# A change to a kernel

A Trainium2 kernel in raw Bass. Each change is traced through the code before it is run; then its result is given, and at the end why.

## The inputs

From the reference program:

~~~python
kernel_name = 'mk_dlrm_tower_d1_rec_r8_0ed058'
~~~

The reference program's inputs, by name, type and shape:

~~~text
dense_ctx: float32 [1024, 16]
ids: int32 [1024, 40]
tbl_0: float32 [12500, 16]
tbl_1: float32 [1000, 16]
tbl_2: float32 [1250, 16]
tbl_3: float32 [1000, 16]
tbl_4: float32 [12500, 16]
tbl_5: float32 [12500, 16]
tbl_6: float32 [12500, 16]
tbl_7: float32 [1000, 16]
tbl_8: float32 [1000, 16]
tbl_9: float32 [12500, 16]
tbl_10: float32 [1250, 16]
tbl_11: float32 [1250, 16]
tbl_12: float32 [1000, 16]
tbl_13: float32 [1000, 16]
tbl_14: float32 [1000, 16]
tbl_15: float32 [125000, 16]
tbl_16: float32 [125000, 16]
tbl_17: float32 [1000, 16]
tbl_18: float32 [1250, 16]
tbl_19: float32 [1000, 16]
tbl_20: float32 [1000, 16]
tbl_21: float32 [125000, 16]
tbl_22: float32 [125000, 16]
tbl_23: float32 [1250, 16]
tbl_24: float32 [12500, 16]
tbl_25: float32 [1000, 16]
tbl_26: float32 [1000, 16]
tbl_27: float32 [12500, 16]
tbl_28: float32 [12500, 16]
tbl_29: float32 [1250, 16]
tbl_30: float32 [1250, 16]
tbl_31: float32 [12500, 16]
tbl_32: float32 [1250, 16]
tbl_33: float32 [12500, 16]
tbl_34: float32 [125000, 16]
tbl_35: float32 [1250, 16]
tbl_36: float32 [12500, 16]
tbl_37: float32 [125000, 16]
tbl_38: float32 [125000, 16]
tbl_39: float32 [125000, 16]
W_top1: float32 [400, 512]
b_top1: float32 [512]
W_top2: float32 [512, 256]
b_top2: float32 [256]
W_top3: float32 [256, 1]
L0_rec_k0: float32 [128, 40, 40]
L0_rec_k1: float32 [128, 128, 40]
L0_rec_k2: float32 [128, 128, 40]
~~~

## The kernel

This version passes the check below. Parts that the changes do not touch are left out, as marked.

~~~python
from contextlib import ExitStack
import numpy as np
import concourse.bass as bass
from concourse import mybir
B, M, D, H = 1024, 40, 16, 128
TILE_B, GROUP_B, CHUNK_B = 128, 32, 8
TILES = B // TILE_B
GROUPS = TILE_B // GROUP_B
CHUNKS = GROUP_B // CHUNK_B
TILE_CHUNKS = GROUPS * CHUNKS
NG = GROUP_B * D
NC = CHUNK_B * D
BANK_M = 512 // H
STEPS = M // BANK_M
GSTEPS = STEPS * CHUNKS
DVE_STEPS = (0, 3, 5, 8)
ACT_STEPS = (1, 2, 4, 6, 7, 9)
NDVE, NACT = len(DVE_STEPS), len(ACT_STEPS)
SUMMED = NACT - 1
STTS = NDVE * BANK_M
ADDS = SUMMED - 1
RING = 5
REP = 3
PR = REP * M
BLOCKS = (M // 2 + 1) // REP
SLOTS = 4
GM = M + 1
TABLES = M
PARTIALS = BANK_M + 2 + BANK_M
CREDIT_STT = 2 * BANK_M
CREDIT_ACT = 2
CREDIT_ADD = 3
CREDIT_ONE = 1
def build(nc, ids, tables, ident_in, mask_in, k0a_in, k0b_in, k1_in, k2_in, w1_in, w1d_in,
          b1_in, w2_in, b2_in, w3_in, dense_in, out):
    f32, f32r, i32 = mybir.dt.float32, mybir.dt.float32r, mybir.dt.int32
    ALU, ACT, AX = mybir.AluOpType, mybir.ActivationFunctionType, mybir.AxisListType
    ctx = ExitStack()
    with ctx:
        def sb(name, shape, dt=f32):
            return ctx.enter_context(nc.sbuf_tensor(name, shape, dt))
        def sem(name):
            return ctx.enter_context(nc.semaphore(name))
        idx = sb("idx", [TILE_B, M], i32)
        rows = sb("rows", [TILE_B, M, D])
        ident = sb("ident", [128, 128])
# ... lines 47 to 51 left out
        k2 = sb("k2", [H, M, H])
        b1 = sb("b1", [128, 4])
        b2 = sb("b2", [128, 2])
        w3 = sb("w3", [128, 2])
        e = sb("e", [M, TILE_B, D])
        eT = sb("eT", [128, TILE_CHUNKS, M])
        eTg = sb("eTg", [128, 2, CHUNKS, M])
        eRep = sb("eRep", [PR, NG])
        prod = sb("prod", [PR, SLOTS, NG])
# ... lines 61 to 64 left out
        scaled = sb("scaled", [128, 4, BANK_M * H])
        part = sb("part", [128, 2, PARTIALS, H])
        x2 = sb("x2", [128, 2, H])
        eBlk = sb("eBlk", [128, 2, CHUNKS, CHUNK_B, GM])
        G = sb("G", [H, 2, GM, TILE_B])
        z1 = sb("z1", [H, B])
        z2 = sb("z2", [H, B])
        z3 = sb("z3", [H, B])
        z3p = sb("z3p", [H, 3, TILE_B])
        y = sb("y", [1, B])
        Gflat = G[:, :, :, :].rearrange("p a m b -> p (a m b)")
        k1raw = Gflat[:, 0:M * H]
        w0a = Gflat[0:PR, M * H:M * H + BLOCKS * H]
        w0b = Gflat[0:PR, M * H + BLOCKS * H:M * H + 2 * BLOCKS * H]
        tail = G[:, 0, :, :].rearrange("p m b -> p (m b)")
        w1 = tail[:, 0:3 * 512].rearrange("p (k n) -> p k n", k=3)
        w2 = tail[:, 3 * 512:5 * 512].rearrange("p (k n) -> p k n", k=4)
        w1d = tail[0:D, 5 * 512:6 * 512]
        dense = tail[0:D, 6 * 512:8 * 512]
        h1 = scaled
        h2 = part[:, :, :, :].rearrange("p s a h -> p (s a h)")[:, 0:2 * 512].rearrange(
            "p (c n) -> p c n", c=2)
        def bank(name):
            return ctx.enter_context(nc.psum_tensor(name, [128, 512], f32))
        Y = [bank(f"Y{i}") for i in range(RING)]
        pP = bank("pP")
        pX1, pG = bank("pX1"), bank("pG")
        e2 = nc.dram_tensor("e2", (2 * M, B * D), f32, kind="Internal").ap()
        idx_in, consts_in, w0_in, k1_loaded, tail_in = map(
            sem, ("idx_in", "consts_in", "w0_in", "k1_loaded", "tail_in"))
        gathered = sem("gathered")
        w0_sum = sem("w0_sum")
        w0_high = sem("w0_high")
        k_ready = sem("k_ready")
        prep_ps = sem("prep_ps")
        e_copied = sem("e_copied")
        e_stored = sem("e_stored")
        eT_ready = sem("eT_ready")
        rep_in = sem("rep_in")
        shift_in = [sem("shift_in01"), sem("shift_in23")]
# ... lines 105 to 112 left out
        stt_done = sem("stt_done")
        act_done = sem("act_done")
# ... lines 115 to 119 left out
        g_copied = sem("g_copied")
        z3_ps = sem("z3_ps")
        z3_copied = sem("z3_copied")
        z3_ready = sem("z3_ready")
        z2_ready = sem("z2_ready")
        blk_clear = sem("blk_clear")
        mlp_ps = sem("mlp_ps")
        mlp_act = sem("mlp_act")
        stored = sem("stored")
        block = ctx.enter_context(nc.Block())
        PRODUCT_AT = [3 + 7 * j // 2 for j in range(BLOCKS)]
        HIGH, LOW, ADD = 2, 3, 8
        PREP_AT = (0, 6, 12, 18, 24, 30)
        Z3_AT = ((0, 24), (0, 34), (1, 4))
        Z3_M = (0, 13, 26, M)
        def wait_bank_free(pe, S, s):
            c, i = divmod(s - RING, STEPS)
            C = S * CHUNKS + c
            if i in DVE_STEPS:
                pe.wait_ge(stt_done, BANK_M * (NDVE * C + DVE_STEPS.index(i) + 1) + CREDIT_STT)
            else:
                pe.wait_ge(act_done, NACT * C + ACT_STEPS.index(i) + 1 + CREDIT_ACT)
        def group_count(T, g):
            return T * (GROUPS // 2) + g // 2 + 1
        def in_steps(bank_work, others):
            for s in range(GSTEPS):
                for at, what in others:
# ... lines 147 to 152 left out
        def all_tiles(eng, tile):
            tile(0, True, False)
            with eng.Fori(1, TILES - 1) as t:
                tile(t, False, False)
            tile(TILES - 1, False, True)
        @block.sync
        def _(sp):
            sp.dma_start(idx[:, :], ids[0:TILE_B, :]).then_inc(idx_in, 16)
            sp.dma_start(ident[:, :], ident_in).then_inc(consts_in, 16)
            sp.dma_start(mask[:, :], mask_in).then_inc(consts_in, 16)
            sp.dma_start(w0a, k0a_in).then_inc(w0_in, 16)
            sp.dma_start(w0b, k0b_in).then_inc(w0_in, 16)
            sp.dma_start(k1raw, k1_in).then_inc(k1_loaded, 16)
            sp.dma_start(k2[:, :, :], k2_in).then_inc(tail_in, 16)
            sp.dma_start(b1[:, :], b1_in).then_inc(tail_in, 16)
            sp.dma_start(b2[:, :], b2_in).then_inc(tail_in, 16)
            sp.dma_start(w3[:, :], w3_in).then_inc(tail_in, 16)
            def store_e(T):
                sp.wait_ge(e_copied, 4 * (T + 1))
                for i in range(2):
                    sp.dma_start(e2[i * M:(i + 1) * M, bass.ds(T * TILE_B * D, TILE_B * D)],
                                 e[:, :, :].rearrange("m b d -> m (b d)")).then_inc(e_stored, 16)
            def shifted(S, j0, n):
                cols = bass.ds(S * NG, NG)
                for j in range(j0, j0 + n):
                    for r in range(REP):
                        at = REP * j + r
                        sp.dma_start(prod[r * M:(r + 1) * M, j % SLOTS, :],
                                     e2[at:at + M, cols]).then_inc(shift_in[j0 % SLOTS // 2], 16)
            def first_blocks(S):
                if not (isinstance(S, int) and S == 0):
                    sp.wait_ge(prod_ready, BLOCKS * S)
                for r in range(REP):
                    sp.dma_start(eRep[r * M:(r + 1) * M, :], e2[0:M, bass.ds(S * NG, NG)]
                                 ).then_inc(rep_in, 16)
                if not (isinstance(S, int) and S == 0):
                    sp.wait_ge(prodL_ready, BLOCKS * S - 1)
                shifted(S, 0, 2)
                if not (isinstance(S, int) and S == 0):
                    sp.wait_ge(prodL_ready, BLOCKS * S)
                shifted(S, 2, 2)
            def last_blocks(S):
                sp.wait_ge(prodL_ready, BLOCKS * S + 2)
                shifted(S, 4, 2)
                sp.wait_ge(prodL_ready, BLOCKS * S + 3)
                shifted(S, 6, 1)
            def next_indices(T):
                sp.wait_ge(prep_ps, 6 * (T - 1) + 4)
                sp.dma_start(idx[:, :], ids[bass.ds(T * TILE_B, TILE_B), :]).then_inc(idx_in, 16)
            def scalars_of(T, g):
                S = T * GROUPS + g
                if g == 0:
                    sp.wait_ge(eT_ready, 2 * (T + 1))
                if not (isinstance(T, int) and S < 2):
                    sp.wait_ge(stt_done, STTS * CHUNKS * (S - 1) + CREDIT_STT)
                    sp.wait_ge(act_done, NACT * CHUNKS * (S - 1) + CREDIT_ACT)
                    sp.wait_ge(g_ps, CHUNKS * (S - 1) + CREDIT_ONE)
                src = eT[:, g * CHUNKS:(g + 1) * CHUNKS, :]
                sp.dma_start(eTg[:, g % 2, :, :], src).then_inc(eTg_in[g % 2], 16)
                for b in range(CHUNK_B):
                    n = slice(b * D, (b + 1) * D)
                    sp.dma_start(eBlk[n, g % 2, :, b, 0:M],
                                 eT[n, g * CHUNKS:(g + 1) * CHUNKS, :]).then_inc(eBlk_in[g % 2], 16)
            def group(T, g, nxt, after, store, indices):
                S = T * GROUPS + g
                if nxt:
                    last_blocks(S + 1)
                    scalars_of(T + (g + 1) // GROUPS, (g + 1) % GROUPS)
                if store:
                    store_e(T + 1)
                    sp.wait_ge(e_stored, 32 * (T + 2))
                if indices:
                    next_indices(T + 2)
                if after:
                    first_blocks(S + 2)
            def tile(T, prepare, indices, last):
                for g in range(GROUPS):
                    group(T, g, not (last and g == GROUPS - 1), not (last and g >= GROUPS - 2),
                          g == 2 and prepare, g == 2 and indices)
            next_indices(1)
            store_e(0)
            sp.wait_ge(e_stored, 32)
            first_blocks(0)
            sp.wait_ge(blk_clear, 3)
            scalars_of(0, 0)
            last_blocks(0)
            first_blocks(1)
            tile(0, True, True, False)
            with sp.Fori(1, TILES - 2) as T:
                tile(T, True, True, False)
            tile(TILES - 2, True, False, False)
            tile(TILES - 1, False, False, True)
            sp.wait_ge(z3_copied, 3 * (TILES - 1))
            sp.wait_ge(z2_ready, TILES - 1)
            sp.dma_start(w1, w1_in).then_inc(tail_in, 16)
            sp.dma_start(w1d, w1d_in).then_inc(tail_in, 16)
            sp.dma_start(w2, w2_in).then_inc(tail_in, 16)
            sp.dma_start(dense, dense_in).then_inc(tail_in, 16)
            sp.wait_ge(mlp_act, 14)
            sp.dma_start(out.rearrange("b one -> one b"), y[:, :]).then_inc(stored, 16)
            sp.wait_ge(stored, 16)
        @block.gpsimd
        def _(pool):
            pool.sem_inc(add_done, CREDIT_ADD)
            def gather(f):
                pool.indirect_dma_start(rows[:, f, :], None, tables[f],
                                        bass.IndirectOffsetOnAxis(idx[:, f:f + 1], 0)
                                        ).then_inc(gathered, 16)
            pool.wait_ge(idx_in, 16)
            for f in range(TABLES):
                gather(f)
            pool.memset(eBlk[:, :, :, :, :], 0.0).then_inc(blk_clear, 1)
            pool.wait_ge(blk_clear, 1)
            pool.wait_ge(consts_in, 32)
            for slot in range(2):
                pool.tensor_copy(eBlk[:, slot, :, :, M],
# ... lines 269 to 279 left out
            def tile(T, gather_next, gather_after):
                for ch in range(TILE_CHUNKS):
                    C = T * TILE_CHUNKS + ch
                    acc = part[:, ch % 2, 0:BANK_M, :].rearrange("p a h -> p (a h)")
                    due = list(fields.get(ch, ())) if (gather_after if ch >= early
                                                       else gather_next) else []
                    if ch == early and due:
                        pool.wait_ge(idx_in, 16 * (T + 3))
                    for i in range(1, SUMMED):
                        k = ch * SUMMED + i
                        pool.wait_ge(act_done, NACT * C + i + 1 + CREDIT_ACT)
                        if i == 1:
                            pool.wait_ge(x2_ready, C)
                            a, b_ = scaled[:, (k - 1) % 4, :], scaled[:, k % 4, :]
                        else:
                            pool.wait_ge(add_done, ADDS * C + (i - 1) + CREDIT_ADD)
                            a, b_ = acc, scaled[:, k % 4, :]
                        pool.tensor_tensor(acc, a, b_, ALU.add).then_inc(add_done, 1)
                        if due and i < 4:
                            gather(due.pop(0))
# ... lines 300 to 309 left out
        def _(dve):
# ... lines 311 to 319 left out
            dve.tensor_tensor(k1L[:, :], k1raw, k1H[:, :].bitcast(f32),
                              ALU.subtract).then_inc(k_ready, 1)
            def product(S, j):
                n = 2 * REP * 16
                if j == 0:
                    dve.wait_ge(rep_in, REP * 16 * (S + 1))
                if j % 2 == 0:
                    pair = j % SLOTS // 2
                    per_group = (4 if pair == 0 else 3) * REP * 16
                    dve.wait_ge(shift_in[pair], per_group * S + (n if j < SLOTS else per_group))
                p = prod[:, j % SLOTS, :]
                dve.tensor_tensor(p, p, eRep[:, :], ALU.mult).then_inc(prod_ready, 1)
            def product_l(S, j):
                dve.wait_ge(prodH_ready, BLOCKS * S + j + 1)
# ... lines 334 to 358 left out
            def group(T, g, nxt, prep, first, zero):
                S = T * GROUPS + g
                def bank_work(s):
                    c, i = divmod(s, STEPS)
                    if i not in DVE_STEPS:
                        return
                    C = S * CHUNKS + c
                    k = DVE_STEPS.index(i)
                    if s == 0:
                        dve.wait_ge(eTg_in[g % 2], 16 * group_count(T, g))
                    if k == 0:
                        dve.wait_ge(x2_ready, C)
                    dve.wait_ge(y_dve, NDVE * C + k + 1)
                    for q in range(BANK_M):
                        u = k * BANK_M + q
                        scalar = eTg[:, g % 2, c, i * BANK_M + q:i * BANK_M + q + 1]
                        y_q = Y[s % RING][:, q * H:(q + 1) * H]
                        acc = part[:, c % 2, BANK_M + u % 2, :]
                        if u < 2:
                            dve.tensor_scalar(acc, y_q, scalar, None,
                                              ALU.mult).then_inc(stt_done, 1)
                        else:
                            dve.wait_ge(stt_done, STTS * C + u - 1 + CREDIT_STT)
                            dve.scalar_tensor_tensor(acc, y_q, scalar, acc, ALU.mult,
                                                     ALU.add).then_inc(stt_done, 1)
# ... lines 384 to 396 left out
            def tile(T, first, last):
                for g in range(GROUPS):
                    end = g == GROUPS - 1
                    group(T, g, not (last and end), g == 2 and not last, first and g == 0, first)
# ... lines 401 to 405 left out
            x_low(0, 0)
            all_tiles(dve, tile)
            sum_x2(TILES * TILE_CHUNKS - 1, 1)
            sum_z3(TILES - 1)
        @block.scalar
        def _(act):
            act.sem_inc(act_done, CREDIT_ACT)
            act.preload_act_table(ACT.Relu)
            act.wait_ge(w0_sum, 1)
            act.activation(w0H[:, :, :].rearrange("p j h -> p (j h)"), w0a,
                           ACT.Copy).then_inc(w0_high, 1)
            act.wait_ge(k1_loaded, 16)
            act.activation(k1H[:, :], k1raw, ACT.Copy).then_inc(w0_high, 1)
            def prep_e(T, r):
                act.wait_ge(prep_ps, 6 * T + r + 1)
                if r == 0 and not (isinstance(T, int) and T == 0):
                    act.wait_ge(e_stored, 32 * T)
                src = pP[0:M, :].rearrange("m (d b) -> m b d", d=4)
                act.activation(e[:, :, 4 * r:4 * r + 4], src, ACT.Copy).then_inc(e_copied, 1)
            def prep_eT(T, r):
                act.wait_ge(prep_ps, 6 * T + 4 + r + 1)
                if r == 0 and not (isinstance(T, int) and T == 0):
                    act.wait_ge(eTg_in[1], 16 * (GROUPS // 2) * T)
                    act.wait_ge(eBlk_in[0], 16 * CHUNK_B * (GROUPS // 2) * T)
                    act.wait_ge(eBlk_in[1], 16 * CHUNK_B * (GROUPS // 2) * T)
                half = TILE_CHUNKS // 2
                act.activation(eT[:, r * half:(r + 1) * half, :].rearrange("n c m -> n (c m)"),
                               pP[:, 0:half * M], ACT.Copy).then_inc(eT_ready, 1)
            def product_h(S, j):
                act.wait_ge(prod_ready, BLOCKS * S + j + 1)
                act.wait_ge(prod_used, BLOCKS * S + max(j - 1, 0))
                act.activation(prodH[:, j % 2, :], prod[:, j % SLOTS, :],
                               ACT.Copy).then_inc(prodH_ready, 1)
            def x_high(S, part_):
                lo, hi = ((0, 3 * NC), (3 * NC, NG))[part_]
                act.wait_ge(prod_used, BLOCKS * (S + 1))
                act.activation(xH[:, lo:hi], pX1[:, lo:hi], ACT.Copy).then_inc(xH_ready, 1)
            def copy_G(C, T, ch):
                act.wait_ge(g_ps, C + 1 + CREDIT_ONE)
                dst = G[:, bass.ds(T % 2, 1), :, ch * CHUNK_B:(ch + 1) * CHUNK_B]
                act.activation(dst.rearrange("h one m b -> h (one b) m"),
                               pG[:, 0:CHUNK_B * GM].rearrange("h (b m) -> h b m", m=GM),
                               ACT.Copy).then_inc(g_copied, 1)
            def copy_z2(T):
                act.wait_ge(g_copied, TILE_CHUNKS * (T + 1))
                act.activation(z2[:, bass.ds(T * TILE_B, TILE_B)],
                               G[:, bass.ds(T % 2, 1), M, :].rearrange("h one b -> h (one b)"),
                               ACT.Copy).then_inc(z2_ready, 1)
            def copy_z3(T, w):
                act.wait_ge(z3_ps, 3 * T + w + 1)
                if w == 0 and not (isinstance(T, int) and T == 0):
                    act.wait_ge(z3_ready, T)
                act.activation(z3p[:, w, :], pG[:, 0:TILE_B], ACT.Copy).then_inc(z3_copied, 1)
            def group(T, g, nxt, prep, first, zero):
                S = T * GROUPS + g
                def bank_work(s):
                    c, i = divmod(s, STEPS)
                    if i not in ACT_STEPS:
                        return
                    C = S * CHUNKS + c
                    k = ACT_STEPS.index(i)
                    if s == ACT_STEPS[0]:
                        act.wait_ge(eTg_in[g % 2], 16 * group_count(T, g))
                    if k < SUMMED:
                        act.wait_ge(add_done, ADDS * C + k)
                        dst = scaled[:, (c * SUMMED + k) % 4, :]
                    else:
                        act.wait_ge(x2_ready, C)
                        dst = part[:, c % 2, BANK_M + 2:PARTIALS, :].rearrange("n a h -> n (a h)")
                    act.wait_ge(y_act, NACT * C + k + 1)
                    for q in range(BANK_M):
                        a = act.activation(dst[:, q * H:(q + 1) * H],
                                           Y[s % RING][:, q * H:(q + 1) * H], ACT.Copy,
                                           scale=eTg[:, g % 2, c, i * BANK_M + q:i * BANK_M + q + 1])
                    a.then_inc(act_done, 1)
# ... lines 481 to 493 left out
                        others.append((PREP_AT[r] + 3, lambda r=r: prep_e(T + 1, r)))
                    for r in range(2):
                        others.append((PREP_AT[4 + r] + 3, lambda r=r: prep_eT(T + 1, r)))
                if nxt:
                    for j, at in enumerate(PRODUCT_AT):
                        others.append((at + HIGH, lambda j=j: product_h(S + 1, j)))
                    others.append((34, lambda: x_high(S + 1, 0)))
                in_steps(bank_work, others)
            def tile(T, first, last):
                for g in range(GROUPS):
                    end = g == GROUPS - 1
                    group(T, g, not (last and end), g == 2 and not last, first and g == 0, first)
            for r in range(4):
                prep_e(0, r)
            prep_eT(0, 0)
            prep_eT(0, 1)
            for j in range(BLOCKS):
                product_h(0, j)
            x_high(0, 0)
            all_tiles(act, tile)
            for ch in range(TILE_CHUNKS - 2, TILE_CHUNKS):
                copy_G((TILES - 1) * TILE_CHUNKS + ch, TILES - 1, ch)
            copy_z2(TILES - 1)
            for w in range(3):
                copy_z3(TILES - 1, w)
            act.wait_ge(tail_in, 64)
            n = 0
            banks = [Y[0], Y[1], Y[2], Y[3]]
            for half in range(2):
                for o in range(4):
                    n += 1
                    act.wait_ge(mlp_ps, n)
                    act.activation(h1[:, o, :], banks[(n - 1) % 4][:, :], ACT.Relu,
                                   bias=b1[:, o:o + 1]).then_inc(mlp_act, 1)
                for o in range(2):
                    n += 1
                    act.wait_ge(mlp_ps, n)
                    act.activation(h2[:, o, :], banks[(n - 1) % 4][:, :], ACT.Relu,
                                   bias=b2[:, o:o + 1]).then_inc(mlp_act, 1)
                n += 1
                act.wait_ge(mlp_ps, n)
                act.activation(y[:, half * 512:(half + 1) * 512], banks[(n - 1) % 4][0:1, :],
                               ACT.Copy).then_inc(mlp_act, 1)
        @block.tensor
        def _(pe):
            pe.sem_inc(g_ps, CREDIT_ONE)
            def prep(T, r):
                if r == 0:
                    pe.wait_ge(gathered, 16 * TABLES * (T + 1))
                    if not (isinstance(T, int) and T == 0):
                        pe.wait_ge(eT_ready, 2 * T)
                elif r < 5:
                    pe.wait_ge(e_copied, 4 * T + r)
                else:
                    pe.wait_ge(eT_ready, 2 * T + 1)
                if r < 4:
                    for q in range(4):
                        a = pe.matmul(pP[0:M, q * TILE_B:(q + 1) * TILE_B], rows[:, :, 4 * r + q],
                                      ident[:, :], start=True, stop=True)
                else:
                    half = TILE_CHUNKS // 2
                    for q in range(half):
                        c = (r - 4) * half + q
                        a = pe.matmul(pP[:, q * M:(q + 1) * M],
                                      e[:, c * CHUNK_B:(c + 1) * CHUNK_B, :].rearrange(
                                          "m b d -> m (b d)"),
                                      ident[0:M, 0:M], start=True, stop=True)
                a.then_inc(prep_ps, 1)
            def add_block(S, j):
                pe.wait_ge(prodL_ready, BLOCKS * S + j + 1)
                if j == 0:
                    pe.wait_ge(xL_ready, 2 * S)
                pe.matmul(pX1[:, :], w0H[:, j, :], prodH[:, j % 2, :], start=j == 0, stop=False)
                pe.matmul(pX1[:, :], w0L[:, j, :], prodH[:, j % 2, :], start=False, stop=False)
                pe.matmul(pX1[:, :], w0H[:, j, :], prodL[:, j % 2, :], start=False,
                          stop=j == BLOCKS - 1).then_inc(prod_used, 1)
            def make_G(C, T, ch):
# ... lines 571 to 581 left out
                pe.matmul(pG[:, 0:CHUNK_B * GM], x2[:, slot, :],
                          eBlk[:, g % 2, c, :, :].rearrange("n b m -> n (b m)"), start=True,
                          stop=True).then_inc(g_ps, 1)
            def z3_part(T, w, m0, m1, more=0):
                if m0 == Z3_M[w]:
                    pe.wait_ge(g_copied, TILE_CHUNKS * (T + 1) + more)
                for m in range(m0, m1):
                    a = pe.matmul(pG[:, 0:TILE_B], k2[:, m, :],
                                  G[:, bass.ds(T % 2, 1), m, :].rearrange("h one b -> h (one b)"),
                                  start=m == Z3_M[w], stop=m == Z3_M[w + 1] - 1)
                if m1 == Z3_M[w + 1]:
                    a.then_inc(z3_ps, 1)
            def group(T, g, nxt, prep_next, first, zero):
                S = T * GROUPS + g
                def bank_work(s):
                    c, i = divmod(s, STEPS)
                    if s == 0:
                        pe.wait_ge(xL_ready, 2 * S + 1)
                    if s == 3 * STEPS:
                        pe.wait_ge(xL_ready, 2 * S + 2)
                    if not (first and s < RING):
                        wait_bank_free(pe, S, s)
                    x, w = slice(c * NC, (c + 1) * NC), slice(i * 512, (i + 1) * 512)
                    pe.matmul(Y[s % RING][:, :], xH[:, x], k1H[:, w], start=True, stop=False)
                    pe.matmul(Y[s % RING][:, :], xH[:, x], k1L[:, w], start=False, stop=False)
                    pe.matmul(Y[s % RING][:, :], xL[:, x], k1H[:, w], start=False,
                              stop=True).then_inc(y_dve if i in DVE_STEPS else y_act, 1)
# ... lines 609 to 620 left out
                if prep_next:
                    for r, at in enumerate(PREP_AT):
                        others.append((at, lambda r=r: prep(T + 1, r)))
                if nxt:
                    for j, at in enumerate(PRODUCT_AT):
                        others.append((at + ADD, lambda j=j: add_block(S + 1, j)))
                in_steps(bank_work, others)
            def tile(T, first, last):
                for g in range(GROUPS):
                    end = g == GROUPS - 1
                    group(T, g, not (last and end), g == 2 and not last, first and g == 0, first)
            pe.wait_ge(consts_in, 32)
            for r in range(6):
                prep(0, r)
            pe.wait_ge(k_ready, 1)
            for j in range(BLOCKS):
                add_block(0, j)
            pe.wait_ge(k_ready, 2)
            all_tiles(pe, tile)
            for ch in range(TILE_CHUNKS - 2, TILE_CHUNKS):
                make_G((TILES - 1) * TILE_CHUNKS + ch, TILES - 1, ch)
            for w in range(3):
                if w:
                    pe.wait_ge(z3_copied, 3 * (TILES - 1) + w)
                z3_part(TILES - 1, w, Z3_M[w], Z3_M[w + 1])
            pe.wait_ge(tail_in, 128)
            pe.wait_ge(z3_ready, TILES)
            pe.wait_ge(z2_ready, TILES)
            pe.wait_ge(stt_done, STTS * TILES * TILE_CHUNKS + CREDIT_STT)
            pe.wait_ge(act_done, NACT * TILES * TILE_CHUNKS + CREDIT_ACT)
            n = 0
            for half in range(2):
                b = slice(half * 512, (half + 1) * 512)
                done = 7 * half
                for o in range(4):
                    oc = slice(o * 128, (o + 1) * 128)
                    ps = Y[n % 4]
                    if n >= 4:
                        pe.wait_ge(mlp_act, n - 3)
                    pe.matmul(ps[:, :], w1[:, 0, oc], z1[:, b], start=True, stop=False)
                    pe.matmul(ps[:, :], w1[:, 1, oc], z2[:, b], start=False, stop=False)
                    pe.matmul(ps[:, :], w1[:, 2, oc], z3[:, b], start=False, stop=False)
                    pe.matmul(ps[:, :], w1d[:, oc], dense[:, b], start=False,
                              stop=True).then_inc(mlp_ps, 1)
                    n += 1
                for o in range(2):
                    pe.wait_ge(mlp_act, done + 4)
                    for k in range(4):
                        a = pe.matmul(Y[n % 4][:, :], w2[:, k, o * 128:(o + 1) * 128],
                                      h1[:, k, :], start=k == 0, stop=k == 3)
                    a.then_inc(mlp_ps, 1)
                    n += 1
                pe.wait_ge(mlp_act, done + 6)
                for k in range(2):
                    a = pe.matmul(Y[n % 4][0:1, :], w3[:, k:k + 1], h2[:, k, :],
                                  start=k == 0, stop=k == 1)
                a.then_inc(mlp_ps, 1)
                n += 1
def _constants():
    mask = (np.arange(128)[:, None] // D == np.arange(CHUNK_B)[None, :]).astype(np.float32)
    return np.eye(128, dtype=np.float32), mask
def kernel(**inputs):
# ... lines 683 to 685 left out
    ident, mask = _constants()
# ... lines 687 to 713 left out
    aps = {k: nc.dram_tensor(k, v.shape, mybir.dt.from_np(v.dtype), kind="ExternalInput").ap()
           for k, v in arrays.items()}
    out = nc.dram_tensor("out", (B, 1), mybir.dt.float32, kind="ExternalOutput").ap()
# ... lines 717 to 723 left out
~~~

## The check

Each version is built for the chip and then run in the instruction-level simulator with its race detector on. The run must end, and the outputs must be finite and agree with the reference within bounds. A version can fail by a data race, a semaphore race, a deadlock, NaN or inf, wrong values, a read of memory that it has not written, or a refusal by the build. The simulator fills memory that was never written with NaN and refuses most reads of bytes that still belong to an earlier tile.

## Change 1, to the kernel above

~~~diff
--- before.py
+++ after.py
@@ -27,6 +27,10 @@
 GM = M + 1
 TABLES = M
 PARTIALS = BANK_M + 2 + BANK_M
+PIECE = 256
+PIECES = ((0, 256), (256, 512), (512, 768), (768, 896), (896, 1024))
+OUTPUTS = 7
+BESIDE = OUTPUTS * (len(PIECES) - 1)
 CREDIT_STT = 2 * BANK_M
 CREDIT_ACT = 2
 CREDIT_ADD = 3
@@ -52,8 +56,14 @@
         k2 = sb("k2", [H, M, H])
         b1 = sb("b1", [128, 4])
         b2 = sb("b2", [128, 2])
+        w1 = sb("w1", [128, 3, 512])
+        w2 = sb("w2", [128, 4, 256])
         w3 = sb("w3", [128, 2])
-        e = sb("e", [M, TILE_B, D])
+        packed = sb("packed", [128, TILE_B * D])
+        e = packed[0:M, :].rearrange("m (b d) -> m b d", d=D)
+        dense = packed[64:64 + D, 0:B]
+        w1d = packed[64:64 + D, B:B + 512]
+        y = packed[96:97, 0:B]
         eT = sb("eT", [128, TILE_CHUNKS, M])
         eTg = sb("eTg", [128, 2, CHUNKS, M])
         eRep = sb("eRep", [PR, NG])
@@ -71,33 +81,29 @@
         z2 = sb("z2", [H, B])
         z3 = sb("z3", [H, B])
         z3p = sb("z3p", [H, 3, TILE_B])
-        y = sb("y", [1, B])
+        h1 = sb("h1", [128, 4, PIECE])
+        h2 = sb("h2", [128, 2, PIECE])
         Gflat = G[:, :, :, :].rearrange("p a m b -> p (a m b)")
         k1raw = Gflat[:, 0:M * H]
         w0a = Gflat[0:PR, M * H:M * H + BLOCKS * H]
         w0b = Gflat[0:PR, M * H + BLOCKS * H:M * H + 2 * BLOCKS * H]
-        tail = G[:, 0, :, :].rearrange("p m b -> p (m b)")
-        w1 = tail[:, 0:3 * 512].rearrange("p (k n) -> p k n", k=3)
-        w2 = tail[:, 3 * 512:5 * 512].rearrange("p (k n) -> p k n", k=4)
-        w1d = tail[0:D, 5 * 512:6 * 512]
-        dense = tail[0:D, 6 * 512:8 * 512]
-        h1 = scaled
-        h2 = part[:, :, :, :].rearrange("p s a h -> p (s a h)")[:, 0:2 * 512].rearrange(
-            "p (c n) -> p c n", c=2)
         def bank(name):
             return ctx.enter_context(nc.psum_tensor(name, [128, 512], f32))
         Y = [bank(f"Y{i}") for i in range(RING)]
         pP = bank("pP")
         pX1, pG = bank("pX1"), bank("pG")
+        FIRST_PREP = (Y[0], Y[1], Y[2], Y[3], Y[4], pP)
         e2 = nc.dram_tensor("e2", (2 * M, B * D), f32, kind="Internal").ap()
         idx_in, consts_in, w0_in, k1_loaded, tail_in = map(
             sem, ("idx_in", "consts_in", "w0_in", "k1_loaded", "tail_in"))
         gathered = sem("gathered")
+        gather_near = sem("gather_near")
         w0_sum = sem("w0_sum")
         w0_high = sem("w0_high")
         k_ready = sem("k_ready")
         prep_ps = sem("prep_ps")
         e_copied = sem("e_copied")
+        e_first = sem("e_first")
         e_stored = sem("e_stored")
         eT_ready = sem("eT_ready")
         rep_in = sem("rep_in")
@@ -129,9 +135,12 @@
         block = ctx.enter_context(nc.Block())
         PRODUCT_AT = [3 + 7 * j // 2 for j in range(BLOCKS)]
         HIGH, LOW, ADD = 2, 3, 8
-        PREP_AT = (0, 6, 12, 18, 24, 30)
+        PREP_AT = (5, 9, 13, 17, 22, 27)
         Z3_AT = ((0, 24), (0, 34), (1, 4))
         Z3_M = (0, 13, 26, M)
+        DENSE_AT = [2 + 56 * n // 10 for n in range(BESIDE)]
+        def dense_bank(n):
+            return pP if n < BESIDE else Y[n % RING]
         def wait_bank_free(pe, S, s):
             c, i = divmod(s - RING, STEPS)
             C = S * CHUNKS + c
@@ -169,26 +178,29 @@
             sp.dma_start(w3[:, :], w3_in).then_inc(tail_in, 16)
             def store_e(T):
                 sp.wait_ge(e_copied, 4 * (T + 1))
-                for i in range(2):
-                    sp.dma_start(e2[i * M:(i + 1) * M, bass.ds(T * TILE_B * D, TILE_B * D)],
-                                 e[:, :, :].rearrange("m b d -> m (b d)")).then_inc(e_stored, 16)
+                for b0, b1_, done in ((0, GROUP_B, e_first), (GROUP_B, TILE_B, e_stored)):
+                    n = (b1_ - b0) * D
+                    src = e[:, b0:b1_, :].rearrange("m b d -> m (b d)")
+                    dst = e2[:, bass.ds(T * TILE_B * D + b0 * D, n)]
+                    for i in range(2):
+                        sp.dma_start(dst[i * M:(i + 1) * M, :], src).then_inc(done, 16)
+            def from_e2(S, row, *pattern):
+                base = e2[row:row + 1, bass.ds(S * NG, NG)]
+                return bass.AP(base.tensor, base.offset,
+                               [(rows_ * B * D, n) for rows_, n in pattern] + [(1, NG)])
             def shifted(S, j0, n):
-                cols = bass.ds(S * NG, NG)
                 for j in range(j0, j0 + n):
-                    for r in range(REP):
-                        at = REP * j + r
-                        sp.dma_start(prod[r * M:(r + 1) * M, j % SLOTS, :],
-                                     e2[at:at + M, cols]).then_inc(shift_in[j0 % SLOTS // 2], 16)
+                    sp.dma_start(prod[:, j % SLOTS, :], from_e2(S, REP * j, (1, REP), (1, M))
+                                 ).then_inc(shift_in[j0 % SLOTS // 2], 16)
             def first_blocks(S):
-                if not (isinstance(S, int) and S == 0):
+                later = not (isinstance(S, int) and S == 0)
+                if later:
                     sp.wait_ge(prod_ready, BLOCKS * S)
-                for r in range(REP):
-                    sp.dma_start(eRep[r * M:(r + 1) * M, :], e2[0:M, bass.ds(S * NG, NG)]
-                                 ).then_inc(rep_in, 16)
-                if not (isinstance(S, int) and S == 0):
+                sp.dma_start(eRep[:, :], from_e2(S, 0, (0, REP), (1, M))).then_inc(rep_in, 16)
+                if later:
                     sp.wait_ge(prodL_ready, BLOCKS * S - 1)
                 shifted(S, 0, 2)
-                if not (isinstance(S, int) and S == 0):
+                if later:
                     sp.wait_ge(prodL_ready, BLOCKS * S)
                 shifted(S, 2, 2)
             def last_blocks(S):
@@ -220,6 +232,7 @@
                     scalars_of(T + (g + 1) // GROUPS, (g + 1) % GROUPS)
                 if store:
                     store_e(T + 1)
+                    sp.wait_ge(e_first, 32 * (T + 2))
                     sp.wait_ge(e_stored, 32 * (T + 2))
                 if indices:
                     next_indices(T + 2)
@@ -231,24 +244,24 @@
                           g == 2 and prepare, g == 2 and indices)
             next_indices(1)
             store_e(0)
-            sp.wait_ge(e_stored, 32)
+            sp.wait_ge(e_first, 32)
             first_blocks(0)
+            last_blocks(0)
             sp.wait_ge(blk_clear, 3)
             scalars_of(0, 0)
-            last_blocks(0)
+            sp.dma_start(w1[:, :, :], w1_in).then_inc(tail_in, 16)
+            sp.dma_start(w1d[:, :], w1d_in).then_inc(tail_in, 16)
+            sp.dma_start(w2[:, :, :], w2_in).then_inc(tail_in, 16)
+            sp.dma_start(dense[:, :], dense_in).then_inc(tail_in, 16)
+            sp.wait_ge(e_stored, 32)
             first_blocks(1)
             tile(0, True, True, False)
             with sp.Fori(1, TILES - 2) as T:
                 tile(T, True, True, False)
             tile(TILES - 2, True, False, False)
             tile(TILES - 1, False, False, True)
-            sp.wait_ge(z3_copied, 3 * (TILES - 1))
-            sp.wait_ge(z2_ready, TILES - 1)
-            sp.dma_start(w1, w1_in).then_inc(tail_in, 16)
-            sp.dma_start(w1d, w1d_in).then_inc(tail_in, 16)
-            sp.dma_start(w2, w2_in).then_inc(tail_in, 16)
-            sp.dma_start(dense, dense_in).then_inc(tail_in, 16)
-            sp.wait_ge(mlp_act, 14)
+            sp.wait_ge(tail_in, 128)
+            sp.wait_ge(mlp_act, OUTPUTS * len(PIECES))
             sp.dma_start(out.rearrange("b one -> one b"), y[:, :]).then_inc(stored, 16)
             sp.wait_ge(stored, 16)
         @block.gpsimd
@@ -261,6 +274,8 @@
             pool.wait_ge(idx_in, 16)
             for f in range(TABLES):
                 gather(f)
+                if f == TABLES - 4:
+                    pool.sem_inc(gather_near, 1)
             pool.memset(eBlk[:, :, :, :, :], 0.0).then_inc(blk_clear, 1)
             pool.wait_ge(blk_clear, 1)
             pool.wait_ge(consts_in, 32)
@@ -320,13 +335,12 @@
             dve.tensor_tensor(k1L[:, :], k1raw, k1H[:, :].bitcast(f32),
                               ALU.subtract).then_inc(k_ready, 1)
             def product(S, j):
-                n = 2 * REP * 16
                 if j == 0:
-                    dve.wait_ge(rep_in, REP * 16 * (S + 1))
+                    dve.wait_ge(rep_in, 16 * (S + 1))
                 if j % 2 == 0:
-                    pair = j % SLOTS // 2
-                    per_group = (4 if pair == 0 else 3) * REP * 16
-                    dve.wait_ge(shift_in[pair], per_group * S + (n if j < SLOTS else per_group))
+                    per_group = 64 if j % SLOTS == 0 else 48
+                    dve.wait_ge(shift_in[j % SLOTS // 2],
+                                per_group * S + (32 if j < SLOTS else per_group))
                 p = prod[:, j % SLOTS, :]
                 dve.tensor_tensor(p, p, eRep[:, :], ALU.mult).then_inc(prod_ready, 1)
             def product_l(S, j):
@@ -406,7 +420,6 @@
             x_low(0, 0)
             all_tiles(dve, tile)
             sum_x2(TILES * TILE_CHUNKS - 1, 1)
-            sum_z3(TILES - 1)
         @block.scalar
         def _(act):
             act.sem_inc(act_done, CREDIT_ACT)
@@ -416,13 +429,14 @@
                            ACT.Copy).then_inc(w0_high, 1)
             act.wait_ge(k1_loaded, 16)
             act.activation(k1H[:, :], k1raw, ACT.Copy).then_inc(w0_high, 1)
-            def prep_e(T, r):
+            def prep_e(T, r, bank=pP):
                 act.wait_ge(prep_ps, 6 * T + r + 1)
                 if r == 0 and not (isinstance(T, int) and T == 0):
+                    act.wait_ge(e_first, 32 * T)
                     act.wait_ge(e_stored, 32 * T)
-                src = pP[0:M, :].rearrange("m (d b) -> m b d", d=4)
+                src = bank[0:M, :].rearrange("m (d b) -> m b d", d=4)
                 act.activation(e[:, :, 4 * r:4 * r + 4], src, ACT.Copy).then_inc(e_copied, 1)
-            def prep_eT(T, r):
+            def prep_eT(T, r, bank=pP):
                 act.wait_ge(prep_ps, 6 * T + 4 + r + 1)
                 if r == 0 and not (isinstance(T, int) and T == 0):
                     act.wait_ge(eTg_in[1], 16 * (GROUPS // 2) * T)
@@ -430,7 +444,7 @@
                     act.wait_ge(eBlk_in[1], 16 * CHUNK_B * (GROUPS // 2) * T)
                 half = TILE_CHUNKS // 2
                 act.activation(eT[:, r * half:(r + 1) * half, :].rearrange("n c m -> n (c m)"),
-                               pP[:, 0:half * M], ACT.Copy).then_inc(eT_ready, 1)
+                               bank[:, 0:half * M], ACT.Copy).then_inc(eT_ready, 1)
             def product_h(S, j):
                 act.wait_ge(prod_ready, BLOCKS * S + j + 1)
                 act.wait_ge(prod_used, BLOCKS * S + max(j - 1, 0))
@@ -451,12 +465,27 @@
                 act.activation(z2[:, bass.ds(T * TILE_B, TILE_B)],
                                G[:, bass.ds(T % 2, 1), M, :].rearrange("h one b -> h (one b)"),
                                ACT.Copy).then_inc(z2_ready, 1)
+            def activate(n):
+                piece, k = divmod(n, OUTPUTS)
+                lo, hi = PIECES[piece]
+                w = hi - lo
+                ps = dense_bank(n)[:, 0:w]
+                if n == 0:
+                    act.wait_ge(tail_in, 128)
+                act.wait_ge(mlp_ps, n + 1)
+                if k < 4:
+                    a = act.activation(h1[:, k, 0:w], ps, ACT.Relu, bias=b1[:, k:k + 1])
+                elif k < 6:
+                    a = act.activation(h2[:, k - 4, 0:w], ps, ACT.Relu, bias=b2[:, k - 4:k - 3])
+                else:
+                    a = act.activation(y[:, lo:hi], ps[0:1, :], ACT.Copy)
+                a.then_inc(mlp_act, 1)
             def copy_z3(T, w):
                 act.wait_ge(z3_ps, 3 * T + w + 1)
                 if w == 0 and not (isinstance(T, int) and T == 0):
                     act.wait_ge(z3_ready, T)
                 act.activation(z3p[:, w, :], pG[:, 0:TILE_B], ACT.Copy).then_inc(z3_copied, 1)
-            def group(T, g, nxt, prep, first, zero):
+            def group(T, g, nxt, prep, first, zero, last):
                 S = T * GROUPS + g
                 def bank_work(s):
                     c, i = divmod(s, STEPS)
@@ -494,6 +523,10 @@
                         others.append((PREP_AT[r] + 3, lambda r=r: prep_e(T + 1, r)))
                     for r in range(2):
                         others.append((PREP_AT[4 + r] + 3, lambda r=r: prep_eT(T + 1, r)))
+                if last:
+                    for n, at in enumerate(DENSE_AT):
+                        if at // GSTEPS == g:
+                            others.append((at % GSTEPS + 2, lambda n=n: activate(n)))
                 if nxt:
                     for j, at in enumerate(PRODUCT_AT):
                         others.append((at + HIGH, lambda j=j: product_h(S + 1, j)))
@@ -502,11 +535,12 @@
             def tile(T, first, last):
                 for g in range(GROUPS):
                     end = g == GROUPS - 1
-                    group(T, g, not (last and end), g == 2 and not last, first and g == 0, first)
+                    group(T, g, not (last and end), g == 2 and not last, first and g == 0, first,
+                          last)
             for r in range(4):
-                prep_e(0, r)
-            prep_eT(0, 0)
-            prep_eT(0, 1)
+                prep_e(0, r, FIRST_PREP[r])
+            for r in range(2):
+                prep_eT(0, r, FIRST_PREP[4 + r])
             for j in range(BLOCKS):
                 product_h(0, j)
             x_high(0, 0)
@@ -514,50 +548,43 @@
             for ch in range(TILE_CHUNKS - 2, TILE_CHUNKS):
                 copy_G((TILES - 1) * TILE_CHUNKS + ch, TILES - 1, ch)
             copy_z2(TILES - 1)
-            for w in range(3):
-                copy_z3(TILES - 1, w)
-            act.wait_ge(tail_in, 64)
-            n = 0
-            banks = [Y[0], Y[1], Y[2], Y[3]]
-            for half in range(2):
-                for o in range(4):
-                    n += 1
-                    act.wait_ge(mlp_ps, n)
-                    act.activation(h1[:, o, :], banks[(n - 1) % 4][:, :], ACT.Relu,
-                                   bias=b1[:, o:o + 1]).then_inc(mlp_act, 1)
-                for o in range(2):
-                    n += 1
-                    act.wait_ge(mlp_ps, n)
-                    act.activation(h2[:, o, :], banks[(n - 1) % 4][:, :], ACT.Relu,
-                                   bias=b2[:, o:o + 1]).then_inc(mlp_act, 1)
-                n += 1
-                act.wait_ge(mlp_ps, n)
-                act.activation(y[:, half * 512:(half + 1) * 512], banks[(n - 1) % 4][0:1, :],
-                               ACT.Copy).then_inc(mlp_act, 1)
+            act.wait_ge(z3_ps, 3 * (TILES - 1) + 1)
+            act.activation(z3[:, B - TILE_B:B], pG[:, 0:TILE_B], ACT.Copy).then_inc(z3_ready, 1)
+            for n in range(BESIDE, OUTPUTS * len(PIECES)):
+                activate(n)
         @block.tensor
         def _(pe):
             pe.sem_inc(g_ps, CREDIT_ONE)
-            def prep(T, r):
+            def prep(T, r, bank=pP):
+                pe.wait_ge(consts_in, 32)
                 if r == 0:
                     pe.wait_ge(gathered, 16 * TABLES * (T + 1))
-                    if not (isinstance(T, int) and T == 0):
+                if bank is pP and not (isinstance(T, int) and T == 0):
+                    if r == 0:
                         pe.wait_ge(eT_ready, 2 * T)
-                elif r < 5:
-                    pe.wait_ge(e_copied, 4 * T + r)
-                else:
-                    pe.wait_ge(eT_ready, 2 * T + 1)
+                    elif r < 4:
+                        pe.wait_ge(e_copied, 4 * T + r)
+                    elif r == 5:
+                        pe.wait_ge(eT_ready, 2 * T + 1)
+                if r == 4:
+                    pe.wait_ge(e_copied, 4 * T + 4)
                 if r < 4:
                     for q in range(4):
-                        a = pe.matmul(pP[0:M, q * TILE_B:(q + 1) * TILE_B], rows[:, :, 4 * r + q],
-                                      ident[:, :], start=True, stop=True)
+                        ps, x = bank[0:M, q * TILE_B:(q + 1) * TILE_B], rows[:, :, 4 * r + q]
+                        if q == 0:
+                            pe.matmul(ps, x, ident[:, :], start=True, stop=True)
+                        else:
+                            a = pe.transpose(ps, x, ident[:, :])
                 else:
                     half = TILE_CHUNKS // 2
                     for q in range(half):
                         c = (r - 4) * half + q
-                        a = pe.matmul(pP[:, q * M:(q + 1) * M],
-                                      e[:, c * CHUNK_B:(c + 1) * CHUNK_B, :].rearrange(
-                                          "m b d -> m (b d)"),
-                                      ident[0:M, 0:M], start=True, stop=True)
+                        ps = bank[:, q * M:(q + 1) * M]
+                        x = e[:, c * CHUNK_B:(c + 1) * CHUNK_B, :].rearrange("m b d -> m (b d)")
+                        if q == 0:
+                            pe.matmul(ps, x, ident[0:M, 0:M], start=True, stop=True)
+                        else:
+                            a = pe.transpose(ps, x, ident[0:M, 0:M])
                 a.then_inc(prep_ps, 1)
             def add_block(S, j):
                 pe.wait_ge(prodL_ready, BLOCKS * S + j + 1)
@@ -591,7 +618,43 @@
                                   start=m == Z3_M[w], stop=m == Z3_M[w + 1] - 1)
                 if m1 == Z3_M[w + 1]:
                     a.then_inc(z3_ps, 1)
-            def group(T, g, nxt, prep_next, first, zero):
+            def dense_output(n):
+                piece, k = divmod(n, OUTPUTS)
+                lo, hi = PIECES[piece]
+                b, w = slice(lo, hi), hi - lo
+                ps = dense_bank(n)[:, 0:w]
+                if n == 0:
+                    pe.wait_ge(tail_in, 128)
+                    pe.wait_ge(eT_ready, 2 * TILES)
+                if 0 < n < BESIDE:
+                    pe.wait_ge(mlp_act, n)
+                if n == BESIDE:
+                    pe.wait_ge(stt_done, STTS * TILES * TILE_CHUNKS + CREDIT_STT)
+                    pe.wait_ge(act_done, NACT * TILES * TILE_CHUNKS + CREDIT_ACT)
+                if n >= BESIDE + RING:
+                    pe.wait_ge(mlp_act, n - RING + 1)
+                if k == 0:
+                    tiles = -(-hi // TILE_B)
+                    pe.wait_ge(z2_ready, tiles)
+                    pe.wait_ge(z3_ready, tiles)
+                if k < 4:
+                    o = slice(k * 128, (k + 1) * 128)
+                    pe.matmul(ps, w1[:, 0, o], z1[:, b], start=True, stop=False)
+                    pe.matmul(ps, w1[:, 1, o], z2[:, b], start=False, stop=False)
+                    pe.matmul(ps, w1[:, 2, o], z3[:, b], start=False, stop=False)
+                    a = pe.matmul(ps, w1d[:, o], dense[:, b], start=False, stop=True)
+                elif k < 6:
+                    pe.wait_ge(mlp_act, OUTPUTS * piece + 4)
+                    for i in range(4):
+                        a = pe.matmul(ps, w2[:, i, (k - 4) * 128:(k - 3) * 128], h1[:, i, 0:w],
+                                      start=i == 0, stop=i == 3)
+                else:
+                    pe.wait_ge(mlp_act, OUTPUTS * piece + 6)
+                    for i in range(2):
+                        a = pe.matmul(ps[0:1, :], w3[:, i:i + 1], h2[:, i, 0:w],
+                                      start=i == 0, stop=i == 1)
+                a.then_inc(mlp_ps, 1)
+            def group(T, g, nxt, prep_next, first, zero, last):
                 S = T * GROUPS + g
                 def bank_work(s):
                     c, i = divmod(s, STEPS)
@@ -621,6 +684,10 @@
                 if prep_next:
                     for r, at in enumerate(PREP_AT):
                         others.append((at, lambda r=r: prep(T + 1, r)))
+                if last:
+                    for n, at in enumerate(DENSE_AT):
+                        if at // GSTEPS == g:
+                            others.append((at % GSTEPS, lambda n=n: dense_output(n)))
                 if nxt:
                     for j, at in enumerate(PRODUCT_AT):
                         others.append((at + ADD, lambda j=j: add_block(S + 1, j)))
@@ -628,10 +695,14 @@
             def tile(T, first, last):
                 for g in range(GROUPS):
                     end = g == GROUPS - 1
-                    group(T, g, not (last and end), g == 2 and not last, first and g == 0, first)
+                    group(T, g, not (last and end), g == 2 and not last, first and g == 0, first,
+                          last)
             pe.wait_ge(consts_in, 32)
+            pe.wait_ge(gather_near, 1)
+            for i in range(10):
+                pe.matmul(pG[:, 0:128], ident[:, :], ident[:, :], start=True, stop=True)
             for r in range(6):
-                prep(0, r)
+                prep(0, r, FIRST_PREP[r])
             pe.wait_ge(k_ready, 1)
             for j in range(BLOCKS):
                 add_block(0, j)
@@ -639,43 +710,13 @@
             all_tiles(pe, tile)
             for ch in range(TILE_CHUNKS - 2, TILE_CHUNKS):
                 make_G((TILES - 1) * TILE_CHUNKS + ch, TILES - 1, ch)
-            for w in range(3):
-                if w:
-                    pe.wait_ge(z3_copied, 3 * (TILES - 1) + w)
-                z3_part(TILES - 1, w, Z3_M[w], Z3_M[w + 1])
-            pe.wait_ge(tail_in, 128)
-            pe.wait_ge(z3_ready, TILES)
-            pe.wait_ge(z2_ready, TILES)
-            pe.wait_ge(stt_done, STTS * TILES * TILE_CHUNKS + CREDIT_STT)
-            pe.wait_ge(act_done, NACT * TILES * TILE_CHUNKS + CREDIT_ACT)
-            n = 0
-            for half in range(2):
-                b = slice(half * 512, (half + 1) * 512)
-                done = 7 * half
-                for o in range(4):
-                    oc = slice(o * 128, (o + 1) * 128)
-                    ps = Y[n % 4]
-                    if n >= 4:
-                        pe.wait_ge(mlp_act, n - 3)
-                    pe.matmul(ps[:, :], w1[:, 0, oc], z1[:, b], start=True, stop=False)
-                    pe.matmul(ps[:, :], w1[:, 1, oc], z2[:, b], start=False, stop=False)
-                    pe.matmul(ps[:, :], w1[:, 2, oc], z3[:, b], start=False, stop=False)
-                    pe.matmul(ps[:, :], w1d[:, oc], dense[:, b], start=False,
-                              stop=True).then_inc(mlp_ps, 1)
-                    n += 1
-                for o in range(2):
-                    pe.wait_ge(mlp_act, done + 4)
-                    for k in range(4):
-                        a = pe.matmul(Y[n % 4][:, :], w2[:, k, o * 128:(o + 1) * 128],
-                                      h1[:, k, :], start=k == 0, stop=k == 3)
-                    a.then_inc(mlp_ps, 1)
-                    n += 1
-                pe.wait_ge(mlp_act, done + 6)
-                for k in range(2):
-                    a = pe.matmul(Y[n % 4][0:1, :], w3[:, k:k + 1], h2[:, k, :],
-                                  start=k == 0, stop=k == 1)
-                a.then_inc(mlp_ps, 1)
-                n += 1
+            pe.wait_ge(g_copied, TILE_CHUNKS * TILES)
+            for m in range(M):
+                a = pe.matmul(pG[:, 0:TILE_B], k2[:, m, :], G[:, (TILES - 1) % 2, m, :],
+                              start=m == 0, stop=m == M - 1)
+            a.then_inc(z3_ps, 1)
+            for n in range(BESIDE, OUTPUTS * len(PIECES)):
+                dense_output(n)
 def _constants():
     mask = (np.arange(128)[:, None] // D == np.arange(CHUNK_B)[None, :]).astype(np.float32)
     return np.eye(128, dtype=np.float32), mask
~~~

### Trace

1. The hunks in order.
- Constants: PIECES, OUTPUTS = 7, BESIDE = 28.
- SBUF: w1, w2, h1 and h2 get their own tensors. `packed` holds e (partitions 0-39), dense and w1d (64-79) and y (96).
- PSUM: FIRST_PREP uses Y[0..4] and pP. New semaphores: gather_near, e_first.
- Schedule: PREP_AT changes, DENSE_AT and dense_bank are added.
- Sync: store_e splits into two column ranges, the shifted and eRep loads become one DMA each, last_blocks(0) moves forward, and the four weight loads on `tail_in` move to the prologue.
- Pool: sem_inc of gather_near.
- DVE: counts for rep_in and shift_in, last sum_z3 removed.
- Scalar: prep banks, activate(n), final z3 copy.
- Tensor: warm matmuls, transposes in prep, dense_output, final 40-matmul z3.

2. Does `packed` overlap? e spans columns 0-2047 of partitions 0-39. dense is columns 0-1023 and w1d 1024-1535, both at partition 64, so both matmul operands share row start 64. y is partition 96, written by ScalarE from PSUM partition 0. The partitions are disjoint.

3. Space, in bytes per partition. Printed tensors before: idx 160, rows 2560, ident 512, k2 20480, b1/b2/w3 32, e 8192, eT 2560, eTg 1280, eRep 2048, prod 8192, scaled 8192, part 10240, x2 1024, eBlk 10496, G 41984, z1-z3 12288, z3p 1536, y 4096, which is 135872. Unprinted declarations (k1H, k1L, w0H, w0L, prodH, prodL, xH, xL, mask) come to about 60448 from their uses. Growth: w1 6144 + w2 4096 + h1 4096 + h2 2048 - y 4096 = 12288. That gives about 208608 against about 212,800, an estimate that fits.

4. store_e: e_first gains 32 per tile and e_stored gains 32 per tile. first_blocks(0) reads columns 0-511, exactly the first range (32*16). `sp.wait_ge(e_stored, 32)` precedes first_blocks(1). Later tiles wait for both. The e overwrite in prep_e waits for both too.

5. shifted: row REP*j + r + m peaks at 18 + 2 + 39 = 59, inside 80 rows. Pair 0 has j = 0, 1, 4, 5 (64) and pair 1 has j = 2, 3, 6 (48). Waits are 32 and 64 for j = 0, 4, and 32 and 48 for j = 2, 6. They match. The source is [3,40,512] against a [120,512] destination; element counts agree at 61440 and the multi-dim side is DRAM, so the partition-step rule on SBUF is kept. Whether the builder demands equal shapes is not stated.

6. Does last_blocks(0) before scalars_of(0,0) deadlock? It needs prodL_ready 3. The printed producers are product_h in the scalar prologue and add_block in the tensor prologue, and neither waits for eTg_in. product_l is partly left out. No printed cycle exists.

7. FIRST_PREP: Y[0..3] are read by prep_e(0, r). PE prep r = 4 waits e_copied 4. Y[4] is read by prep_eT(0,0), and bank work with s < RING skips its wait. ACT runs product_h after prep_eT in strict FIFO, and PE waits prodL_ready, which follows prodH_ready. The copy of Y[4] is therefore behind PE's first write there.

8. Transposes: x [128,40] with a 128 identity gives [40,128]; x [40,128] with a 40 identity gives [128,40]. Fp32 in and out. Nothing accumulates, so has_written bits do not matter.

9. dense_output: n = 0 waits tail_in 128 and eT_ready 16, so pP is free. n = 1..27 wait mlp_act n on the single bank. n = 28 waits stt_done and act_done totals. n >= 33 waits mlp_act n - 4, matching the ring of 5. Piece 3 (n = 21) waits z2_ready 7 and z3_ready 7. Only DVE produces the first seven z3_ready increments; ACT's eighth needs z3_ps 22, issued by PE after that wait. The two producers are ordered. h1 of a later piece is rewritten only after a later mlp_ps, and PE is in order.

10. DENSE_AT: n = 21 gives 2 + 1176//10 = 119, so g = 2 and step 39. ACT appends it at 41, with GSTEPS = 40. Is an entry past 39 dropped? If so, mlp_act stays at 21 and PE's n = 22 never starts. in_steps is partly left out, so this stays open.

11. tail_in. The first four loads in the sync prologue are k2, b1, b2, w3, at 16 each: 64. Who orders the read of k2 in z3_part? `pe.matmul(pG[:, 0:TILE_B], k2[:, m, :], ...)` runs for tile T - 1 beside a later tile. Printed PE code waits tail_in only at the very end before the change. The sum could not exceed 64 there before: w1 was issued after `sp.wait_ge(z3_copied, 3 * (TILES - 1))`, which needs those very z3 parts. For the starting version to pass, some left-out line must wait tail_in at no more than 64, and to cover k2 among four unordered loads it must be 64, unless something else orders k2's load before that read. The diff leaves the left-out lines unchanged.

12. What would 64 mean after the change? Sync now issues w1, w1d, w2 and dense on `tail_in` after prodL_ready 3, blk_clear 3 and scalars_of(0,0). Does any wait before them need k2's completion? Printed ones are prep_ps, e_copied, e_first, prodL_ready, blk_clear and eT_ready. The printed scalar and tensor prologues contain no tail_in wait; short left-out parts of the Pool and DVE prologues have no use for k2, b1, b2 or w3. So eight DMAs can be in flight on one semaphore. The Trainium skill's DMA text states that completion is not FIFO per issuing engine and that two DMAs in flight sharing a semaphore can let a threshold pass before the earlier one has landed. Increments from w1 or dense can make up 64 while k2's slow 2.6 MB load is unfinished.

13. Do the new full waits close it? `pe.wait_ge(tail_in, 128)` stands at n = 0 in the last tile, and z3_part for tile 0 comes six tiles earlier. It comes too late. The scalar wait of 128 is also in the last tile.

14. Ranking: the intermediate wait on tail_in, if there is one, is ambiguous from the second tile on, before the last-tile question of step 10. The fault would be reported as a semaphore wait that different increments can meet, with the k2 read behind it as the unordered access. That wait and its value are inferred rather than printed, which leaves some doubt. Forecast: a semaphore race on tail_in.

Verdict before the run: it fails with a semaphore race (chance of passing: 27 in 100).

### Result

The version passed the check.

## Why change 1 passed

A near version failed with a data race:

~~~text
PsumBankConflict: PSUM bank conflict (core 0): Activation READ(pP) and the earlier PE WRITE(pP) both use PSUM bank 5, partitions 0-31, and nothing orders them: the earlier instruction is PE instruction #4614 and engine Activation is only synchronized with PE instructions through #4599.
Prior Instruction I-11662 :  PE Matmult out=[dt.float32@pP_set+256:[[512, 128], [1, 256]]] in=[dt.float32@z3_set:[[1024, 128], [1, 256]], dt.float32@w1_set+1152:[[1536, 128], [1, 128]]] start_tensor_calc=False stop_tensor_calc=False tile_size=(128, 128) tile_position=(0, 0) 
[cut]
~~~

From that version to this one:

~~~diff
--- before.py
+++ after.py
@@ -140,4 +140,6 @@
         Z3_M = (0, 13, 26, M)
         DENSE_AT = [2 + 56 * n // 10 for n in range(BESIDE)]
+        def dense_bank(n):
+            return pP if n < BESIDE else Y[n % RING]
         def wait_bank_free(pe, S, s):
             c, i = divmod(s - RING, STEPS)
@@ -468,5 +470,5 @@
                 lo, hi = PIECES[piece]
                 w = hi - lo
-                ps = pP[:, n % 2 * PIECE:n % 2 * PIECE + w]
+                ps = dense_bank(n)[:, 0:w]
                 if n == 0:
                     act.wait_ge(tail_in, 128)
@@ -621,10 +623,15 @@
                 lo, hi = PIECES[piece]
                 b, w = slice(lo, hi), hi - lo
-                ps = pP[:, n % 2 * PIECE:n % 2 * PIECE + w]
+                ps = dense_bank(n)[:, 0:w]
                 if n == 0:
                     pe.wait_ge(tail_in, 128)
                     pe.wait_ge(eT_ready, 2 * TILES)
-                if n >= 2:
-                    pe.wait_ge(mlp_act, n - 1)
+                if 0 < n < BESIDE:
+                    pe.wait_ge(mlp_act, n)
+                if n == BESIDE:
+                    pe.wait_ge(stt_done, STTS * TILES * TILE_CHUNKS + CREDIT_STT)
+                    pe.wait_ge(act_done, NACT * TILES * TILE_CHUNKS + CREDIT_ACT)
+                if n >= BESIDE + RING:
+                    pe.wait_ge(mlp_act, n - RING + 1)
                 if k == 0:
                     tiles = -(-hi // TILE_B)
~~~

The easiest place to break is the dense tower run beside the last tile. Outputs 0 to 27 all go through the one bank pP, written by PE and read by ScalarE. `if 0 < n < BESIDE: pe.wait_ge(mlp_act, n)` makes PE start output n only after ScalarE has finished reading output n - 1.

The near version alternated halves, `pP[:, n % 2 * PIECE:n % 2 * PIECE + w]`, and waited only `mlp_act, n - 1` from n = 2. Its columns were disjoint but its bank was not. The message shows PE writing pP+256 from z3 columns 0-255 with w1 at 1152 = 2*512 + 128. That is output 1, third matmul. The ScalarE read is likely output 0.

The deciding rule, that two engines must not be unordered on one bank and quadrant even at different columns, is in the message and on the Trainium skill's PSUM page.

From n = 28 outputs rotate over Y[0..4]. The totals on `stt_done` and `act_done` show that the earlier readers of Y[0..4] are done. From n = 33, `pe.wait_ge(mlp_act, n - RING + 1)` covers reuse of the same bank five outputs later. `pe.wait_ge(eT_ready, 2 * TILES)` clears the last prep reads of pP before n = 0.

The trace in hindsight. Step 14 went wrong. Step 11's inference, "For the starting version to pass, some left-out line must wait tail_in at no more than 64", holds only if nothing else orders k2's load before the read; step 13 is sound, but step 14 made the assumed existence, place and effect of that unseen wait into the verdict. The printed code does not show whether there is such a wait, or whether the new loads' increments are ordered after it, or after the increments it counts, and either order would make them safe, so it supports an open question, not a semaphore race. The run reported none on `tail_in`. Whether an intermediate wait there could pass before k2 lands on a chip is not run.

Step 9 had the decisive line, "n = 1..27 wait mlp_act n on the single bank", but did not test it against the bank rule or give it weight in step 14.

Step 7 says the copy of Y[4] "is therefore behind PE's first write there". The order is the reverse: the copy precedes PE's first `bank_work` write to Y[4], which comes after the wait for `xL_ready`.

Step 6 names product_h and add_block as producers of `prodL_ready`. Neither raises it: product_h raises `prodH_ready`, for which product_l waits, and add_block itself waits for `prodL_ready`.

Step 10's question is answered by the run: had the activation at 41 been dropped, PE would hang at n = 22.

To carry over. When a change makes PE write one part of a PSUM bank while ScalarE drains another, check that the wait covers the previous read of the whole bank, not of the same columns. Leave a suspicion that rests on an inferred, unprinted wait as an open question.
